# A change to a kernel

A Trainium2 kernel in Tile. Each change is traced through the code before it is run; then its result is given, and at the end why.

## The inputs

The reference program's inputs, by name, type and shape:

~~~text
x: float32 [4, 512, 128, 64]
L0_conv_ln_attn_g: float32 [8192]
L0_conv_ln_attn_b: float32 [8192]
L0_conv_ln_freq_g: float32 [8192]
L0_conv_ln_freq_b: float32 [8192]
L0_conv_ln_time_g: float32 [8192]
L0_conv_ln_time_b: float32 [8192]
L0_conv_Wk: float32 [8192, 64]
L0_conv_Wv: float32 [8192, 64]
L0_conv_Wr: float32 [8192, 64]
L0_conv_Wo: float32 [64, 8192]
L0_conv_w_decay: float32 [64]
L0_conv_freq_W: float32 [64, 64, 3]
L0_conv_freq_b: float32 [64]
L0_conv_time_W: float32 [8192, 1, 3]
L0_conv_time_b: float32 [8192]
L0_conv_time_ln_g: float32 [8192]
L0_conv_time_ln_b: float32 [8192]
L0_conv_ffn_W1: float32 [64, 256]
L0_conv_ffn_b1: float32 [256]
L0_conv_ffn_W2: float32 [256, 64]
L0_conv_ffn_b2: float32 [64]
L1_conv_w_real: float32 [64, 128, 128]
L1_conv_w_imag: float32 [64, 128, 128]
~~~

## The kernel

This version passes the check below.

~~~python
from contextlib import ExitStack
import numpy as np
import concourse.bass as bass
import concourse.tile as tile
from concourse import mybir
from concourse.masks import make_identity
from concourse._compat import with_exitstack
F32 = mybir.dt.float32
AF = mybir.ActivationFunctionType
ALU = mybir.AluOpType
PSUM = bass.MemoryType.PSUM
DRAM = bass.MemoryType.DRAM
P = 128
T = 512
NF = 128
H = 64
D = NF * H
NCH = D // P
SL = 512
NS = D // SL
NPR = NCH // 2
NT = T // P
S = 64
FF = 4 * H
M = 128
KMA = 25
HALO = KMA // 2
MODES = np.concatenate([np.arange(0, M, 2), np.arange(1, M, 2)])
EPS = 1e-5
G1, B1, G2, B2, G3, B3, TB, G4, B4, W0, W1, W2 = range(12)
@with_exitstack
def conv_seq_kernel(
    ctx: ExitStack,
    tc: tile.TileContext,
    x: bass.AP,
    xt: bass.AP,
    vecs: bass.AP,
    wkvr: bass.AP,
    wo: bass.AP,
    wdec: bass.AP,
    wconv: bass.AP,
    fbias: bass.AP,
    w1: bass.AP,
    fb1: bass.AP,
    w2: bass.AP,
    fb2: bass.AP,
    wri: bass.AP,
    dft: bass.AP,
    dfte: bass.AP,
    idft: bass.AP,
    avg: bass.AP,
    avgh: bass.AP,
    out: bass.AP,
):
    B = x.shape[0]
    dram = ctx.enter_context(tc.tile_pool(name="dram", bufs=1, space=DRAM))
    x4 = [dram.tile([T, D], F32, tag=f"x4_{b}", name=f"x4_{b}") for b in range(B)]
    layer0(tc, dram, x, xt, vecs, wkvr, wo, wdec, wconv, fbias, w1, fb1, w2, fb2, x4)
    layer1(tc, x4, wri, dft, dfte, idft, avg, avgh, out)
@with_exitstack
def layer0(ctx, tc, dram, x, xt, vecs, wkvr, wo, wdec, wconv, fbias, w1, fb1, w2, fb2, x4):
    nc = tc.nc
    B = x.shape[0]
    x2d = [dram.tile([NCH, P, T], F32, tag=f"x2_{b}", name=f"x2_{b}") for b in range(B)]
    tod = [dram.tile([NCH, P, T], F32, tag=f"to_{b}", name=f"to_{b}") for b in range(B)]
    cgd = dram.tile([NCH, P], F32, tag="cgd", name="cgd")
    const = ctx.enter_context(tc.tile_pool(name="const", bufs=1))
    fr = ctx.enter_context(tc.tile_pool(name="fr", bufs=3))
    bk = ctx.enter_context(tc.tile_pool(name="bk", bufs=2))
    rowp = ctx.enter_context(tc.tile_pool(name="rowp", bufs=1))
    tiny = ctx.enter_context(tc.tile_pool(name="tiny", bufs=2))
    ps_a = ctx.enter_context(tc.tile_pool(name="ps_a", bufs=1, space=PSUM))
    ps_c = ctx.enter_context(tc.tile_pool(name="ps_c", bufs=1, space=PSUM))
    ps_s = ctx.enter_context(tc.tile_pool(name="ps_s", bufs=1, space=PSUM))
    ps_m = ctx.enter_context(tc.tile_pool(name="ps_m", bufs=1, space=PSUM))
    ps_p = ctx.enter_context(tc.tile_pool(name="ps_p", bufs=1, space=PSUM))
    def two(pool, tag):
        return pool.tile([P, 2, SL], F32, tag=tag, name=tag)
    ident = const.tile([P, P], F32, name="ident")
    make_identity(nc, ident)
    mhalf = const.tile([P, NT], F32, name="mhalf")
    nc.gpsimd.memset(mhalf, -0.5)
    ones = const.tile([P, 32], F32, name="ones")
    nc.gpsimd.memset(ones, 1.0)
    pick = const.tile([P, 2], F32, name="pick")
    nc.gpsimd.memset(pick, 0.0)
    for q in range(4):
        nc.gpsimd.memset(pick[32 * q : 32 * q + 1, q % 2 : q % 2 + 1], 1.0 / D)
    onesd = const.tile([P, 1], F32, name="onesd")
    nc.gpsimd.memset(onesd, 1.0 / D)
    def load(name, src):
        t = const.tile(list(src.shape), F32, name=name)
        nc.scalar.dma_start(t, src)
        return t
    vec = load("vec", vecs)
    wc_sb = load("wc_sb", wconv)
    dec = load("dec", wdec)
    fb_sb = load("fb_sb", fbias)
    w1_sb = load("w1_sb", w1)
    fb1_sb = load("fb1_sb", fb1)
    w2_sb = load("w2_sb", w2)
    fb2_sb = load("fb2_sb", fb2)
    sel = const.tile([P, 2, 2, S], F32, name="sel")
    for k in range(2):
        for i in range(2):
            nc.vector.tensor_copy(sel[:, k, i, :], ident[:, k * S : (k + 1) * S])
    nc.scalar.activation(dec, dec, AF.Exp)
    nc.scalar.activation(dec, dec, AF.Exp, scale=-1.0)
    decb = const.tile([P, T], F32, name="decb")
    nc.vector.tensor_copy(decb, dec.to_broadcast([P, T]))
    cb = const.tile([P, NCH], F32, name="cb")
    cgr = const.tile([P, NCH // 4, P], F32, name="cgr")
    tb_all = const.tile([P, NCH], F32, name="tb_all")
    fix = const.tile([P, NCH, 2], F32, name="fix")
    def prepare():
        cg = tiny.tile([P, NCH], F32, tag="t0", name="cg", bufs=1)
        pc = two(ps_c, "c")
        for k, v in ((0, B2), (1, G2)):
            o = pc[:, k, :]
            nc.tensor.matmul(o[:, 0:NCH], lhsT=wc_sb[:, 0:P], rhs=vec[:, v, :], start=True, stop=True)
            nc.tensor.matmul(
                o[0:H, 1:NCH], lhsT=wc_sb[H:P, P:], rhs=vec[H:P, v, 0 : NCH - 1], start=False, stop=True,
                skip_group_check=True,
            )
            nc.tensor.matmul(
                o[H:P, 0 : NCH - 1], lhsT=wc_sb[0:H, P:], rhs=vec[0:H, v, 1:NCH], start=False, stop=True,
                skip_group_check=True,
            )
        nc.vector.tensor_scalar(cb, pc[:, 0, 0:NCH], fb_sb, None, ALU.add)
        nc.vector.tensor_scalar_mul(cg, pc[:, 1, 0:NCH], -1.0)
        pg = two(ps_c, "c")
        nc.tensor.transpose(pg[0:NCH, 0, 0:P], cg, ident)
        cgt = tiny.tile([NCH, P], F32, tag="cgt", name="cgt", bufs=1)
        nc.vector.tensor_copy(cgt, pg[0:NCH, 0, 0:P])
        nc.scalar.dma_start(cgd, cgt)
        cg4 = cgd.rearrange("(i q) p -> q i p", q=4)
        for q in range(4):
            nc.scalar.dma_start(cgr[32 * q : 32 * q + 1, :, :], cg4[q : q + 1])
        t0 = tiny.tile([P, NCH], F32, tag="t0", name="t0", bufs=1)
        t1 = tiny.tile([P, NCH], F32, tag="t1", name="t1", bufs=1)
        nc.vector.tensor_tensor(t0, vec[:, W0, :], vec[:, B3, :], ALU.mult)
        nc.vector.tensor_tensor(t1, vec[:, W1, :], vec[:, B3, :], ALU.mult)
        nc.vector.tensor_tensor(t1, t1, t0, ALU.add)
        nc.vector.tensor_scalar_mul(fix[:, :, 0], t1, -1.0)
        nc.vector.tensor_scalar_mul(fix[:, :, 1], t0, -1.0)
        nc.vector.tensor_tensor(tb_all, vec[:, W2, :], vec[:, B3, :], ALU.mult)
        nc.vector.tensor_tensor(tb_all, tb_all, t1, ALU.add)
        nc.vector.tensor_tensor(tb_all, tb_all, vec[:, TB, :], ALU.add)
        for k in (W0, W1, W2):
            nc.vector.tensor_tensor(vec[:, k, :], vec[:, k, :], vec[:, G3, :], ALU.mult)
    sums = {}
    def rsqrt(rs, var):
        nc.gpsimd.tensor_scalar(rs, var, EPS, None, ALU.add)
        nc.gpsimd.tensor_tensor(rs, rs, mhalf, ALU.pow)
    def cols(name):
        return tiny.tile([P, NT], F32, tag=name, name=name)
    def spread(ps, col):
        for t in range(NT):
            nc.tensor.matmul(
                ps[:, t * P : (t + 1) * P], lhsT=col[:, t : t + 1].to_broadcast([P, P]), rhs=ident,
                start=True, stop=True,
            )
    def add_up(st, i, pair, squares, first, last):
        for j in range(2):
            for k, src in ((0, pair), (1, squares)):
                q = 2 * j + k
                nc.tensor.matmul(
                    st[32 * q : 32 * q + 32, :], lhsT=ones, rhs=src[:, j, :],
                    start=first, stop=last,
                )
    def finish(st, ps, tag):
        s_sb = rowp.tile([P, SL], F32, tag="s", name="s_sb")
        nc.scalar.copy(s_sb, st)
        pm = ps()
        for t in range(NT):
            nc.tensor.matmul(
                pm[:, 0, 2 * t : 2 * t + 2], lhsT=s_sb[:, t * P : (t + 1) * P], rhs=pick,
                start=True, stop=True,
            )
        me = tiny.tile([P, NT, 2], F32, tag=f"me{tag}", name="me")
        nc.vector.tensor_copy(me.rearrange("p t k -> p (t k)"), pm[:, 0, 0 : 2 * NT])
        return me[:, :, 0], me[:, :, 1]
    def moments(mean, square, tag):
        var, rs, mrs = cols(f"var{tag}"), cols(f"rs{tag}"), cols(f"mrs{tag}")
        nc.vector.tensor_tensor(var, mean, mean, ALU.mult)
        nc.vector.tensor_tensor(var, square, var, ALU.subtract)
        rsqrt(rs, var)
        nc.vector.tensor_tensor(mrs, mean, rs, ALU.mult)
        return rs, mrs
    def rows(ps, a, b, names):
        pb = ps()
        spread(pb[:, 0, :], a)
        spread(pb[:, 1, :], b)
        both = rowp.tile([P, 2, SL], F32, tag=names, name=names)
        nc.scalar.copy(both, pb)
        return both[:, 0, :], both[:, 1, :]
    def pair_of(row):
        return row.unsqueeze(1).to_broadcast([P, 2, SL])
    def load_x(b, i):
        xp = fr.tile([P, 2, SL], F32, tag="xp", name="xp")
        nc.sync.dma_start(xp, xt[b, 2 * i : 2 * i + 2].rearrange("c p t -> p c t"))
        return xp
    def c_bank():
        return two(ps_c, "c")
    attention = {}
    carried = {}
    causal = {}
    free_s = [True]
    def project(b):
        pa = two(ps_m, "m") if b == 1 else two(ps_a, "a")
        if b == 0:
            psum_w = two(ps_m, "m")
            psum_q = ps_p.tile([P, SL], F32, tag="p", name="psum_q")
            st = ps_s.tile([P, SL], F32, tag="s", name="st")
        else:
            stt = rowp.tile([P, NT, NS, 6], F32, tag="stt", name="stt")
        waiting = None
        for i in range(NPR):
            first, last = i == 0, i == NPR - 1
            wq = fr.tile([P, 2, 4 * S + 1], F32, tag="wq", name="wq")
            nc.sync.dma_start(wq[:, :, 0 : 4 * S], wkvr[2 * i : 2 * i + 2].rearrange("c p s -> p c s"))
            xp = load_x(b, i)
            if b == 0:
                nc.gpsimd.memset(wq[:, :, 4 * S :], 1.0)
                for j in range(2):
                    c = 2 * i + j
                    at = dict(start=c == 0, stop=c == NCH - 1)
                    w = wq[:, j, :]
                    nc.tensor.matmul(psum_w[:, 0, 0:2], lhsT=w[:, 0:P], rhs=vec[:, G1 : B1 + 1, c], **at)
                    nc.tensor.matmul(psum_w[0:S, 1, 0:2], lhsT=w[:, P : P + S], rhs=vec[:, G1 : B1 + 1, c], **at)
                    nc.tensor.matmul(psum_q[S:P, 0 : S + 1], lhsT=w[:, P + S : P + 2 * S], rhs=w[:, P + S :], **at)
                sq1 = bk.tile([P, 2, SL], F32, tag="sq", name="sq1", bufs=3)
                nc.scalar.activation(sq1, xp, AF.Square)
                if waiting is not None:
                    add_up(st, *waiting, i == 1, False)
                waiting = i, xp, sq1
            else:
                s, h = i // 2, i % 2 * 2
                xk = fr.tile([P, 2, SL], F32, tag="xk", name="xk", bufs=2)
                nc.sync.dma_start(
                    xk, x[b, h * P : (h + 2) * P, s * SL : (s + 1) * SL].rearrange("(t p) d -> p t d", p=P)
                )
                for t in range(2):
                    nc.vector.bn_stats(stt[:, h + t, s, :], xk[:, t, :])
            for j in range(2):
                w = wq[:, j, 0 : 3 * S]
                nc.vector.tensor_scalar_mul(w, w, vec[:, G1, 2 * i + j : 2 * i + j + 1])
            for j in range(2):
                for k in range(2):
                    nc.tensor.matmul(
                        pa[:, k, :], lhsT=wq[:, j, k * P : (k + 1) * P], rhs=xp[:, j, :],
                        start=first and j == 0, stop=last and j == 1,
                    )
                yield 1.0
        if b == 0:
            add_up(st, *waiting, False, True)
        kvrg = rowp.tile([P, 2, SL], F32, tag="kvrg", name="kvrg")
        nc.scalar.copy(kvrg, pa)
        if b == 0:
            attention[b] = kvrg, st, psum_w, psum_q
        else:
            attention[b] = kvrg, stt
    def attend_and_convolve(b):
        kvrg, *left = attention.pop(b)
        rs, sq = cols("rs1"), cols("sq1")
        mean = cols("mean1")
        var = cols("var1")
        if b == 0:
            st, psum_w, psum_q = left
            m1, s1 = finish(st, c_bank, 1)
            nc.vector.tensor_copy(mean, m1)
            nc.vector.tensor_copy(sq, s1)
            nc.vector.tensor_tensor(var, mean, mean, ALU.mult)
            nc.vector.tensor_tensor(var, sq, var, ALU.subtract)
        else:
            stt, = left
            mv = tiny.tile([P, NT, 2], F32, tag="mv", name="mv")
            for t in range(NT):
                nc.vector.bn_aggr(mv[:, t, :], stt[:, t, :, :])
            nc.vector.tensor_copy(mean, mv[:, :, 0])
            nc.vector.tensor_tensor(sq, mean, mean, ALU.mult)
            nc.vector.tensor_tensor(sq, sq, mv[:, :, 1], ALU.add)
            nc.vector.tensor_copy(var, mv[:, :, 1])
        rsqrt(rs, var)
        if b == 0:
            w_sb = const.tile([P, 2, 2], F32, name="w_sb")
            nc.vector.tensor_copy(w_sb[:, 0, :], psum_w[:, 0, 0:2])
            nc.vector.tensor_copy(w_sb[0:S, 1, :], psum_w[0:S, 1, 0:2])
            pw = two(ps_c, "c")
            for q, (k, n) in enumerate(((0, P), (1, P), (0, S))):
                nc.tensor.matmul(
                    pw[:, 0, 2 * q : 2 * q + 2], lhsT=sel[0:n, k, :, :].rearrange("p i s -> p (i s)"),
                    rhs=w_sb[0:n, q // 2, :], start=True, stop=True,
                )
            gw = sums["gw"] = const.tile([P, 3], F32, name="gw")
            bw = sums["bw"] = const.tile([P, 3], F32, name="bw")
            pw3 = pw[:, 0, 0:6].rearrange("p (q k) -> p q k", k=2)
            nc.vector.tensor_scalar_mul(gw, pw3[:, :, 0], -1.0)
            nc.vector.tensor_copy(bw, pw3[:, :, 1])
            qo = sums["qo"] = const.tile([P, S + 1], F32, name="qo")
            nc.vector.tensor_copy(qo[S:P, 0:S], psum_q[S:P, 0:S])
            nc.vector.tensor_scalar_mul(qo[S:P, S:], psum_q[S:P, S : S + 1], 1.0 / D)
        gw, bw, qo = sums["gw"], sums["bw"], sums["qo"]
        rb, mb = rows(c_bank, rs, mean, "rm")
        yield CHAIN
        pk = two(ps_a, "a")
        for k in range(2):
            nc.tensor.matmul(
                pk[:, k, :], lhsT=sel[:, k, :, :].rearrange("p i s -> p (i s)"), rhs=kvrg[:, 0, :],
                start=True, stop=True,
            )
        kv = fr.tile([P, 2, SL], F32, tag="x1", name="kv")
        for k in range(2):
            nc.vector.scalar_tensor_tensor(kv[:, k, :], mb, gw[:, k : k + 1], pk[:, k, :], ALU.mult, ALU.add)
            nc.vector.tensor_tensor(kv[:, k, :], kv[:, k, :], rb, ALU.mult)
        pr = two(ps_a, "a")
        nc.tensor.matmul(
            pr[:, 0, :], lhsT=sel[0:S, 0, :, :].rearrange("p i s -> p (i s)"), rhs=kvrg[0:S, 1, :],
            start=True, stop=True,
        )
        nc.vector.tensor_scalar(kv[:, 1, :], kv[:, 1, :], bw[:, 1:2], None, ALU.add)
        nc.vector.scalar_tensor_tensor(kv[:, 0, :], kv[:, 0, :], bw[:, 0:1], kv[:, 1, :], ALU.add, ALU.mult)
        yield CHAIN
        state = rowp.tile([P, SL], F32, tag="state", name="state")
        nc.vector.tensor_tensor_scan(state, decb, kv[:, 0, :], 0.0, ALU.mult, ALU.add)
        rg = rowp.tile([P, SL], F32, tag="rg", name="rg")
        nc.vector.scalar_tensor_tensor(rg, mb, gw[:, 2:3], pr[:, 0, :], ALU.mult, ALU.add)
        nc.vector.tensor_tensor(rg, rg, rb, ALU.mult)
        nc.scalar.activation(rg, rg, AF.Sigmoid, bias=bw[:, 2:3])
        rst = rowp.tile([P, SL], F32, tag="rst", name="rst")
        nc.vector.tensor_tensor(rst, rg, state, ALU.mult)
        yield CHAIN
        pq = two(ps_c, "c")
        nc.tensor.matmul(pq[S:P, 0, :], lhsT=qo[S:P, 0:S], rhs=rst[S:P, :], start=True, stop=True)
        hs = rowp.tile([P, SL], F32, tag="rg", name="hs")
        nc.vector.scalar_tensor_tensor(hs[S:P, :], kvrg[S:P, 1, :], 2.0, pq[S:P, 0, :], ALU.mult, ALU.add)
        nc.vector.tensor_tensor(hs[S:P, :], hs[S:P, :], rst[S:P, :], ALU.mult)
        pe = two(ps_a, "a")
        for t in range(NT):
            tt = slice(t * P, (t + 1) * P)
            nc.tensor.matmul(pe[:, 0, t : t + 1], lhsT=rst[S:P, tt], rhs=qo[S:P, S:], start=True, stop=True)
            nc.tensor.matmul(pe[:, 1, t : t + 1], lhsT=hs[S:P, tt], rhs=onesd[S:P, :], start=True, stop=True)
        mean2 = cols("mean2")
        nc.vector.tensor_tensor(mean2, pe[:, 0, 0:NT], mean, ALU.add)
        nc.vector.tensor_tensor(sq, pe[:, 1, 0:NT], sq, ALU.add)
        rs, mrs = moments(mean2, sq, 2)
        rb, mb = rows(c_bank, rs, mrs, "rm")
        yield CHAIN
        st = ps_s.tile([P, SL], F32, tag="s", name="st")
        free_s[0] = False
        x1s, zs, waiting = {}, {}, {}
        def attend(i):
            xp = load_x(b, i)
            wo_sb = fr.tile([P, P], F32, tag="wo", name="wo_sb")
            nc.sync.dma_start(wo_sb, wo[:, i, :])
            at = two(ps_a, "a")
            for j in range(2):
                js = slice(j * S, (j + 1) * S)
                nc.tensor.matmul(at[:, j, :], lhsT=wo_sb[js, :], rhs=rst[js, :], start=True, stop=True)
            x1 = x1s[i] = fr.tile([P, 2, SL], F32, tag="x1", name="x1")
            nc.vector.tensor_tensor(x1, at, xp, ALU.add)
            z = zs[i] = fr.tile([P, 2, SL], F32, tag="z", name="z", bufs=4)
            for j in range(2):
                c = 2 * i + j
                nc.vector.scalar_tensor_tensor(z[:, j, :], x1[:, j, :], vec[:, G2, c : c + 1], rb, ALU.mult, ALU.mult)
        def convolve(i):
            z = zs[i]
            cv = two(ps_m, "m") if b > 0 and i % 2 else c_bank()
            for j in range(2):
                q = (2 * i + j) % 4 * 32
                nc.tensor.matmul(
                    cv[:, j, :], lhsT=cgr[q : q + 1, i // 2, :], rhs=mb[q : q + 1, :], start=True, stop=False
                )
            for j in range(2):
                if 2 * i + j > 0:
                    prev = z[:, 0, :] if j else zs[i - 1][:, 1, :]
                    nc.tensor.matmul(cv[0:H, j, :], lhsT=wc_sb[H:P, P:], rhs=prev[H:P, :], start=False,
                                     stop=False)
                if 2 * i + j < NCH - 1:
                    after = zs[i + 1][:, 0, :] if j else z[:, 1, :]
                    nc.tensor.matmul(cv[H:P, j, :], lhsT=wc_sb[0:H, P:], rhs=after[0:H, :], start=False,
                                     stop=False)
            for j in range(2):
                nc.tensor.matmul(cv[:, j, :], lhsT=wc_sb[:, 0:P], rhs=z[:, j, :], start=False, stop=True)
            for j in range(2):
                c = 2 * i + j
                nc.scalar.activation(cv[:, j, :], cv[:, j, :], AF.Gelu_apprx_tanh, bias=cb[:, c : c + 1])
            x2 = two(bk, "x2")
            nc.vector.tensor_tensor(x2, cv, x1s.pop(i), ALU.add)
            nc.gpsimd.dma_start(x2d[b][2 * i : 2 * i + 2].rearrange("c p t -> p c t"), x2)
            sq2 = bk.tile([P, 2, SL], F32, tag="sq", name="sq2", bufs=3)
            nc.scalar.activation(sq2, x2, AF.Square)
            zs.pop(i - 1, None)
            waiting[i] = x2, sq2
        for i in range(NPR + 3):
            if i > 2:
                add_up(st, i - 3, *waiting.pop(i - 3), i == 3, i == NPR + 2)
            if 1 < i < NPR + 2:
                convolve(i - 2)
                yield 5.0
            if i < NPR:
                attend(i)
            yield 2.0
        mean3, sq3 = finish(st, lambda: two(ps_a, "a"), 3)
        free_s[0] = True
        carried[b] = rows(c_bank, *moments(mean3, sq3, 3), "rm3")
    def fetch(tag, src, b, i):
        t = bk.tile([P, 2, SL + 2], F32, tag=tag, name=tag, bufs=3 if tag == "kx" else 2)[:, :, 0:SL]
        nc.sync.dma_start(t, src[b][2 * i : 2 * i + 2].rearrange("c p t -> p c t"))
        return t
    def convolve_time(b):
        rb, mb = carried.pop(b)
        st = two(ps_a, "a")[:, 0, :] if b == B - 1 else ps_p.tile([P, SL], F32, tag="p", name="st4")
        waiting = {}
        for i in range(NPR + 2):
            if i > 1:
                add_up(st, i - 2, *waiting.pop(i - 2), i == 2, i == NPR + 1)
            if i < NPR:
                x2 = fetch("kx", x2d, b, i)
                xr = two(bk, "kd")
                nc.vector.tensor_tensor(xr, x2, pair_of(rb), ALU.mult)
                xh = bk.tile([P, 2, SL + 2], F32, tag="kh", name="xh")
                nc.gpsimd.memset(xh[:, :, 0:2], 0.0)
                nc.vector.tensor_tensor(xh[:, :, 2:], xr, pair_of(mb), ALU.subtract)
                to = bk.tile([P, 2, SL], F32, tag="k3", name="to", bufs=3)
                for j in range(2):
                    c = slice(2 * i + j, 2 * i + j + 1)
                    nc.scalar.activation(
                        to[:, j, :], xh[:, j, 2:], AF.Identity, bias=tb_all[:, c], scale=vec[:, W2, c]
                    )
                    for k, w in ((1, W1), (0, W0)):
                        nc.vector.scalar_tensor_tensor(
                            to[:, j, :], xh[:, j, k : SL + k], vec[:, w, c], to[:, j, :], ALU.mult, ALU.add
                        )
                cc = slice(2 * i, 2 * i + 2)
                nc.vector.tensor_tensor(to[:, :, 0:2], to[:, :, 0:2], fix[:, cc, :], ALU.add)
                nc.gpsimd.dma_start(tod[b][cc].rearrange("c p t -> p c t"), to)
                sq = bk.tile([P, 2, SL], F32, tag="sq4", name="sq4", bufs=2)
                nc.scalar.activation(sq, to, AF.Square)
                waiting[i] = to, sq
            yield 1.0
        mean, sq = finish(st, c_bank, 4)
        rs, mrs = moments(mean, sq, 4)
        causal[b] = rows(c_bank, rs, mrs, "rm" if b == B - 1 else "rm4")
    def feed_forward(b):
        rb, mb = causal.pop(b)
        def residual(i):
            x2 = fetch("kx", x2d, b, i)
            to = fetch("kh", tod, b, i)
            d = two(bk, "kd")
            nc.vector.tensor_tensor(d, to, pair_of(rb), ALU.mult)
            nc.vector.tensor_tensor(d, d, pair_of(mb), ALU.subtract)
            x3 = bk.tile([P, 2, SL], F32, tag="k3", name="x3", bufs=3)
            for j in range(2):
                c = slice(2 * i + j, 2 * i + j + 1)
                nc.scalar.activation(d[:, j, :], d[:, j, :], AF.Identity, bias=vec[:, B4, c], scale=vec[:, G4, c])
            nc.vector.tensor_tensor(x3, d, x2, ALU.add)
            return x3
        x3s = {0: residual(0)}
        mids, x4s, obs = {}, {}, {}
        def widen(c, m):
            x3 = x3s[c // 2][:, c % 2, :]
            pm = c_bank() if m else two(ps_m, "m")
            for h in range(2):
                hs = slice(h * H, (h + 1) * H)
                nc.tensor.matmul(
                    pm[:, h, :], lhsT=w1_sb[hs, m * P : (m + 1) * P], rhs=x3[hs, :], start=True, stop=True
                )
            mid = mids[c, m] = bk.tile([P, 2, SL], F32, tag="mid", name="mid", bufs=4)
            nc.scalar.activation(mid, pm, AF.Gelu_apprx_tanh, bias=fb1_sb[:, m : m + 1])
        def narrow(c):
            pa = ps_p.tile([P, SL], F32, tag="p", name="pa")
            for m in range(2):
                mid = mids.pop((c, m))
                for h in range(2):
                    nc.tensor.matmul(
                        pa[h * H : (h + 1) * H, :], lhsT=w2_sb[:, m, :], rhs=mid[:, h, :],
                        start=(m == 0), stop=(m == 1),
                    )
            x4t = x4s[c] = bk.tile([P, SL], F32, tag="x4t", name="x4t", bufs=3)
            nc.vector.scalar_tensor_tensor(x4t, pa, fb2_sb, x3s[c // 2][:, c % 2, :], ALU.add, ALU.add)
            if c % 2:
                x3s.pop(c // 2)
        def store(c):
            x4t = x4s.pop(c)
            pool, tag = (ps_s, "s") if free_s[0] else (ps_p, "p")
            pt = pool.tile([P, NT, P], F32, tag=tag, name="pt")
            for t in range(NT):
                nc.tensor.transpose(pt[:, t, :], x4t[:, t * P : (t + 1) * P], ident)
            s = c // 4
            if c % 4 == 0:
                obs[s] = bk.tile([P, NT, SL], F32, tag="ob", name="ob")
            nc.scalar.copy(obs[s][:, :, c % 4 * P : (c % 4 + 1) * P], pt)
            if c % 4 == 3:
                nc.gpsimd.dma_start(
                    x4[b][:, s * SL : (s + 1) * SL].rearrange("(t p) d -> p t d", p=P), obs.pop(s)
                )
        for c in range(NCH + 2):
            if c < NCH:
                widen(c, 0)
                widen(c, 1)
            if c % 2 == 0 and c // 2 + 1 < NPR:
                x3s[c // 2 + 1] = residual(c // 2 + 1)
            yield 2.0
            if 0 < c <= NCH:
                narrow(c - 1)
            if c > 1:
                store(c - 2)
            yield 2.5
    CHAIN = 2.0
    def run(stage, b):
        for weight in stage(b):
            yield weight / whole[stage]
    def in_turn(*pairs):
        at, running = [0.0, 0.0], [None, None]
        def step(k):
            n = int(at[k])
            stage, b = pairs[n][k]
            if running[k] is None:
                if stage in needed and b not in needed[stage]:
                    return False
                running[k] = run(stage, b)
            share = next(running[k], None)
            if share is None:
                running[k] = None
                at[k] = n + 1.0
            else:
                at[k] = min(at[k] + share, n + 0.999)
            return True
        while min(at) < len(pairs):
            n = int(min(at))
            k = 1 if at[1] < at[0] + pairs[n][2] else 0
            if at[k] >= len(pairs) or not step(k):
                step(1 - k)
    def nothing(b):
        yield 1.0
    J, A, C, F = project, attend_and_convolve, convolve_time, feed_forward
    needed = {A: attention, C: carried, F: causal}
    whole = {J: 2.0 * NPR, A: 4 * CHAIN + 7.0 * NPR + 6.0, C: NPR + 2.0, F: 4.5 * (NCH + 2), nothing: 1.0}
    with tc.manual_schedule(engines={nc.tensor.engine}):
        for _ in project(0):
            pass
        prepare()
        in_turn(
            ((A, 0), (J, 1), -0.08),
            ((A, 1), (C, 0), 0.06),
            ((J, 2), (F, 0), 0.06),
            ((A, 2), (C, 1), 0.06),
            ((J, 3), (F, 1), 0.06),
            ((A, 3), (C, 2), 0.06),
            ((C, 3), (F, 2), -0.08),
            ((nothing, 3), (F, 3), 0.0),
        )
@with_exitstack
def layer1(ctx, tc, x4, wri, dft, dfte, idft, avg, avgh, out):
    nc = tc.nc
    B = len(x4)
    CG = 4
    G = 2
    const = ctx.enter_context(tc.tile_pool(name="const1", bufs=1))
    spec = ctx.enter_context(tc.tile_pool(name="spec", bufs=1))
    io = ctx.enter_context(tc.tile_pool(name="io", bufs=2))
    ps = ctx.enter_context(tc.tile_pool(name="ps", bufs=4, space=PSUM))
    def load(name, src):
        t = const.tile(list(src.shape), F32, name=name)
        nc.scalar.dma_start(t, src)
        return t
    dft_sb = load("dft_sb", dft)
    dfte_sb = load("dfte_sb", dfte)
    idft_sb = load("idft_sb", idft)
    avg_sb = load("avg_sb", avg)
    avgh_sb = load("avgh_sb", avgh)
    def bank(tag):
        return ps.tile([P, SL], F32, tag=tag, name=tag)
    def by_c(row):
        return row.rearrange("p (a c l) -> p a l c", c=H, l=2)
    def by_n(row):
        return row.rearrange("p (a l c) -> p a l c", c=H, l=2)
    def evacuate(i, dst, src):
        if i % 2:
            nc.scalar.copy(dst, src)
        else:
            nc.vector.tensor_copy(dst, src)
    def slab(b, s):
        xin = io.tile([P, NT, SL], F32, tag="xin", name="xin", bufs=3)
        nc.sync.dma_start(
            xin, x4[b][:, s * SL : (s + 1) * SL].rearrange("(c p) d -> p c d", p=P)
        )
        return xin
    def transform(b, xf):
        for s in range(NS):
            c = slice(s * SL, (s + 1) * SL)
            xin = slab(b, s)
            edge = io.tile([H, SL], F32, tag="edge", name="edge")
            for r in range(2):
                nc.gpsimd.dma_start(edge[32 * r : 32 * r + HALO, :], x4[b][0:HALO, c])
                nc.gpsimd.dma_start(edge[32 * r + HALO : 32 * r + 2 * HALO, :], x4[b][T - HALO : T, c])
            uv = []
            for op in (ALU.add, ALU.subtract):
                t = io.tile([P, 2, SL], F32, tag=f"uv{len(uv)}", name="uv")
                nc.vector.tensor_tensor(t, xin[:, 0:2, :], xin[:, 2:4, :], op)
                uv.append(t)
            pf = [bank("a"), bank("a")]
            for r in range(2):
                at = slice(32 * r, 32 * r + 2 * HALO)
                for h in range(2):
                    hs = slice(h * H, (h + 1) * H)
                    nc.tensor.matmul(pf[r][hs, :], lhsT=dfte_sb[at, hs], rhs=edge[at, :], start=True, stop=False)
            for r in range(2):
                for i in range(2):
                    for h in range(2):
                        nc.tensor.matmul(
                            pf[r][h * H : (h + 1) * H, :], lhsT=dft_sb[:, h, i, r, :], rhs=uv[h][:, i, :],
                            start=False, stop=(i == 1),
                        )
            for r in range(2):
                nc.scalar.copy(by_c(xf[:, r, c]), by_n(pf[r]))
    def mix(xf):
        xc = xf.rearrange("p b r (a c l) -> p b r a c l", c=H, l=2)
        for g in range(H // CG):
            w = io.tile([P, CG, 3, M], F32, tag="w", name="w")
            nc.sync.dma_start(w[:, :, 0:2, :], wri[:, g * CG : (g + 1) * CG, :, :])
            nc.gpsimd.tensor_scalar(w[:, :, 2, :], w[:, :, 1, :], -1.0, 0.0, ALU.mult, ALU.add)
            for q in range(CG // 2):
                c0 = g * CG + 2 * q
                py = [bank("b"), bank("b")]
                for r in range(2):
                    for j in range(2):
                        o = py[r][:, j * G * NF : (j + 1) * G * NF]
                        nc.tensor.matmul(
                            o, lhsT=w[:, 2 * q + j, r, :], rhs=xc[:, :, 0, :, c0 + j, :], start=True,
                            stop=False,
                        )
                        nc.tensor.matmul(
                            o, lhsT=w[:, 2 * q + j, 2 if r == 0 else 0, :], rhs=xc[:, :, 1, :, c0 + j, :],
                            start=False, stop=True,
                        )
                for r in range(2):
                    for b in range(G):
                        evacuate(
                            b,
                            xc[:, b, r, :, c0 : c0 + 2, :],
                            py[r].rearrange("p (c b a l) -> p b a c l", c=2, b=G, l=2)[:, b],
                        )
    def invert(b, xf):
        halves = {}
        def waves(s):
            c = slice(s * SL, (s + 1) * SL)
            out = []
            for i in range(2):
                eo = [bank("a"), bank("a")]
                for r in range(2):
                    for h in range(2):
                        hs = slice(h * H, (h + 1) * H)
                        nc.tensor.matmul(
                            eo[h], lhsT=idft_sb[hs, r, i, :], rhs=xf[hs, r, c],
                            start=(r == 0), stop=(r == 1),
                        )
                even = io.tile([P, SL], F32, tag="even", name="even")
                nc.scalar.copy(even, eo[0])
                pm = io.tile([P, 2, SL], F32, tag=f"uv{i}", name="pm")
                for k, op in enumerate((ALU.add, ALU.subtract)):
                    nc.vector.tensor_tensor(pm[:, k, :], even, eo[1], op)
                out.append(pm)
            halves[s] = out
        def trends(s):
            c = slice(s * SL, (s + 1) * SL)
            xin = slab(b, s)
            halo = io.tile([P, SL], F32, tag="halo", name="halo")
            for j in range(NT):
                at = 32 * j
                if j > 0:
                    nc.sync.dma_start(halo[at : at + HALO, :], x4[b][j * P - HALO : j * P, c])
                    at += HALO
                if j + 1 < NT:
                    nc.sync.dma_start(halo[at : at + HALO, :], x4[b][(j + 1) * P : (j + 1) * P + HALO, c])
            po = [bank("b") for _ in range(NT)]
            for j in range(NT):
                nc.tensor.matmul(po[j], lhsT=avg_sb[:, j, :], rhs=xin[:, j, :], start=True, stop=False)
            for j in range(NT):
                at = slice(32 * j, 32 * j + (HALO if j in (0, NT - 1) else 2 * HALO))
                nc.tensor.matmul(po[j], lhsT=avgh_sb[at, :], rhs=halo[at, :], start=False, stop=True)
            pm = halves.pop(s)
            for j in range(NT):
                nc.vector.tensor_tensor(by_n(xin[:, j, :]), by_n(po[j]), by_c(pm[j % 2][:, j // 2, :]), ALU.add)
            nc.scalar.dma_start(out[b, :, c].rearrange("(c p) d -> p c d", p=P), xin)
        for s in range(NS + 1):
            if s < NS:
                waves(s)
            if s > 0:
                trends(s - 1)
    with tc.manual_schedule(engines={nc.tensor.engine}):
        for b0 in range(0, B, G):
            xf = spec.tile([P, G, 2, D], F32, tag="xf", name="xf")
            for b in range(G):
                transform(b0 + b, xf[:, b, :, :])
            mix(xf)
            for b in range(G):
                invert(b0 + b, xf[:, b, :, :])
def _constants():
    a = np.zeros((T, T))
    for t in range(T):
        for s in range(t - HALO, t + KMA - HALO):
            a[t, min(max(s, 0), T - 1)] += 1.0 / KMA
    around = np.zeros((T, T))
    for t in range(T):
        for s in range(t - HALO, t + KMA - HALO):
            around[t, s % T] += 1.0 / KMA
    k, n = MODES, np.arange(T)
    angle = 2.0 * np.pi * ((k[:, None] * n[None, :]) % T) / T
    waves = np.stack([np.cos(angle), -np.sin(angle)])
    dft = waves @ (np.eye(T) - around)
    dft = np.stack([dft[:, :H, : T // 2], dft[:, H:, : T // 2]])
    at = np.concatenate([np.arange(HALO), np.arange(T - HALO, T)])
    edge = (waves @ (around - a))[:, :, at]
    dfte = np.zeros((2, 32, M))
    dfte[:, : 2 * HALO] = edge.transpose(0, 2, 1)
    weight = np.where(k == 0, 1.0, 2.0)[:, None] / T
    idft = waves * weight
    idft[1, k == 0] = 0.0
    tiles = [slice(i * P, (i + 1) * P) for i in range(NT)]
    avg = np.stack([a[s, s].T for s in tiles], axis=1)
    avgh = np.zeros((NT, 32, P))
    for j, s in enumerate(tiles):
        at = [t for t in range(s.start - HALO, s.start) if t >= 0]
        at += [t for t in range(s.stop, s.stop + HALO) if t < T]
        avgh[j, : len(at)] = a[s][:, at].T
    c = {
        "dft": dft.transpose(3, 0, 1, 2).reshape(2, P, 2, 2, H).transpose(1, 2, 0, 3, 4),
        "dfte": dfte.reshape(2 * 32, M),
        "idft": idft[:, :, : T // 2].reshape(2, M, 2, P).transpose(1, 0, 2, 3),
        "avg": avg,
        "avgh": avgh.reshape(P, P),
    }
    return {n: v.astype(np.float32) for n, v in c.items()}
def _inputs(x, i):
    def cols(v):
        return v.reshape(NCH, P).T
    time_w = i["time_W"].reshape(D, 3)
    vecs = [i[n] for n in ("ln_attn_g", "ln_attn_b", "ln_freq_g", "ln_freq_b", "ln_time_g")]
    vecs += [i[n] for n in ("ln_time_b", "time_b", "time_ln_g", "time_ln_b")]
    vecs += [time_w[:, k] for k in range(3)]
    wkvr = np.concatenate([i["Wk"], i["Wv"], i["Wr"], i["Wo"].T], axis=1)
    wo = i["Wo"].reshape(S, NPR, 2, P).transpose(2, 0, 1, 3)
    taps = i["freq_W"].transpose(2, 1, 0)
    wconv = np.zeros((P, 3 * H), np.float32)
    for a in range(2):
        for b in range(2):
            wconv[a * H : (a + 1) * H, b * H : (b + 1) * H] = taps[a - b + 1]
    wconv[H:, 2 * H :] = taps[0]
    wconv[:H, 2 * H :] = taps[2]
    b = x.shape[0]
    a = {
        "x": x.reshape(b, T, D),
        "xt": x.reshape(b, T, D).transpose(0, 2, 1).reshape(b, NCH, P, T),
        "vecs": np.stack([cols(v) for v in vecs], axis=1),
        "wkvr": wkvr.reshape(NCH, P, 4 * S),
        "wo": wo.reshape(P, NPR, P),
        "wdec": np.concatenate([i["w_decay"]] * 2)[:, None],
        "wconv": wconv,
        "fbias": np.concatenate([i["freq_b"]] * 2)[:, None],
        "w1": np.concatenate([i["ffn_W1"]] * 2, axis=0),
        "fb1": i["ffn_b1"].reshape(2, P).T,
        "w2": i["ffn_W2"].reshape(2, P, H).transpose(1, 0, 2),
        "fb2": np.concatenate([i["ffn_b2"]] * 2)[:, None],
        "wri": np.stack([i["w_real"], i["w_imag"]], axis=2)[:, MODES][..., MODES].transpose(1, 0, 2, 3),
        **_constants(),
    }
    return {n: np.ascontiguousarray(v) for n, v in a.items()}
def kernel(**inputs):
    import concourse.bacc as _bacc
    from concourse.bass_utils import run_bass_kernel_spmd as _run
    given = {n.split("_conv_", 1)[-1]: np.asarray(v) for n, v in inputs.items()}
    x = given.pop("x")
    arrays = _inputs(x, given)
    nc = _bacc.Bacc("TRN2", target_bir_lowering=False, num_devices=1)
    args = [nc.dram_tensor(f"in_{n}", v.shape, F32, kind="ExternalInput").ap() for n, v in arrays.items()]
    args.append(nc.dram_tensor("out_0", (x.shape[0], T, D), F32, kind="ExternalOutput").ap())
    with tile.TileContext(nc) as tc:
        conv_seq_kernel(tc, *args)
    r = _run(nc, [{f"in_{n}": v for n, v in arrays.items()}], core_ids=[0])
    return r.results[0]["out_0"].reshape(x.shape)
~~~

## The check

Each version is built for the chip and then run in the instruction-level simulator with its race detector on. The run must end, and the outputs must be finite and agree with the reference within bounds. A version can fail by a data race, a semaphore race, a deadlock, NaN or inf, wrong values, a read of memory that it has not written, or a refusal by the build. The simulator fills memory that was never written with NaN and refuses most reads of bytes that still belong to an earlier tile. Tile gives a tile its slot at its first write; tiles of one tag take their slots in the order in which the code first writes them, while other ready work may be reordered; a deadlock over slots is found when the kernel is built. The race detector takes semaphore waits and drains, with what follows from them, as order. Queue order serves between TensorE's matmuls and transposes, except in the row-tile case below; on another engine it does not order a compute instruction's write after an earlier compute instruction's read, whatever the distance. It also counts as data races, when nothing orders them, two engines on one PSUM bank and 32-partition quadrant, reads included; two matmuls from different row tiles of one tiling mode into one bank and quadrant; and two Pool instructions in which different Q7 cores both read or both write the same 16 partitions, the cores being counted from each operand's start partition. A wait on an engine's compute instruction covers its earlier compute instructions. Most reads of SBUF or PSUM bytes last written under another tensor's name are refused, padding included.

## Change 1, to the kernel above

~~~diff
--- before.py
+++ after.py
@@ -168,10 +168,11 @@
                     st[32 * q : 32 * q + 32, :], lhsT=ones, rhs=src[:, j, :],
                     start=first, stop=last,
                 )
-    def finish(st, ps, tag):
+    def finish(st, tag):
         s_sb = rowp.tile([P, SL], F32, tag="s", name="s_sb")
         nc.scalar.copy(s_sb, st)
-        pm = ps()
+        yield CHAIN
+        pm = c_bank()
         for t in range(NT):
             nc.tensor.matmul(
                 pm[:, 0, 2 * t : 2 * t + 2], lhsT=s_sb[:, t * P : (t + 1) * P], rhs=pick,
@@ -202,9 +203,11 @@
         return xp
     def c_bank():
         return two(ps_c, "c")
-    attention = {}
+    projected = {}
+    scanned = {}
     carried = {}
     causal = {}
+    begin = {}
     free_s = [True]
     def project(b):
         pa = two(ps_m, "m") if b == 1 else two(ps_a, "a")
@@ -229,7 +232,7 @@
                     nc.tensor.matmul(psum_w[:, 0, 0:2], lhsT=w[:, 0:P], rhs=vec[:, G1 : B1 + 1, c], **at)
                     nc.tensor.matmul(psum_w[0:S, 1, 0:2], lhsT=w[:, P : P + S], rhs=vec[:, G1 : B1 + 1, c], **at)
                     nc.tensor.matmul(psum_q[S:P, 0 : S + 1], lhsT=w[:, P + S : P + 2 * S], rhs=w[:, P + S :], **at)
-                sq1 = bk.tile([P, 2, SL], F32, tag="sq", name="sq1", bufs=3)
+                sq1 = bk.tile([P, 2, SL], F32, tag="sq", name="sq1")
                 nc.scalar.activation(sq1, xp, AF.Square)
                 if waiting is not None:
                     add_up(st, *waiting, i == 1, False)
@@ -257,17 +260,17 @@
         kvrg = rowp.tile([P, 2, SL], F32, tag="kvrg", name="kvrg")
         nc.scalar.copy(kvrg, pa)
         if b == 0:
-            attention[b] = kvrg, st, psum_w, psum_q
+            projected[b] = kvrg, st, psum_w, psum_q
         else:
-            attention[b] = kvrg, stt
-    def attend_and_convolve(b):
-        kvrg, *left = attention.pop(b)
+            projected[b] = kvrg, stt
+    def scan(b):
+        kvrg, *left = projected.pop(b)
         rs, sq = cols("rs1"), cols("sq1")
         mean = cols("mean1")
         var = cols("var1")
         if b == 0:
             st, psum_w, psum_q = left
-            m1, s1 = finish(st, c_bank, 1)
+            m1, s1 = yield from finish(st, 1)
             nc.vector.tensor_copy(mean, m1)
             nc.vector.tensor_copy(sq, s1)
             nc.vector.tensor_tensor(var, mean, mean, ALU.mult)
@@ -301,7 +304,7 @@
             nc.vector.tensor_copy(qo[S:P, 0:S], psum_q[S:P, 0:S])
             nc.vector.tensor_scalar_mul(qo[S:P, S:], psum_q[S:P, S : S + 1], 1.0 / D)
         gw, bw, qo = sums["gw"], sums["bw"], sums["qo"]
-        rb, mb = rows(c_bank, rs, mean, "rm")
+        rb, mb = rows(c_bank, rs, mean, "rm3")
         yield CHAIN
         pk = two(ps_a, "a")
         for k in range(2):
@@ -309,7 +312,7 @@
                 pk[:, k, :], lhsT=sel[:, k, :, :].rearrange("p i s -> p (i s)"), rhs=kvrg[:, 0, :],
                 start=True, stop=True,
             )
-        kv = fr.tile([P, 2, SL], F32, tag="x1", name="kv")
+        kv = two(fr, "x1") if b == 0 else fr.tile([P, 2, SL], F32, tag="xk", name="kv", bufs=2)
         for k in range(2):
             nc.vector.scalar_tensor_tensor(kv[:, k, :], mb, gw[:, k : k + 1], pk[:, k, :], ALU.mult, ALU.add)
             nc.vector.tensor_tensor(kv[:, k, :], kv[:, k, :], rb, ALU.mult)
@@ -320,14 +323,14 @@
         )
         nc.vector.tensor_scalar(kv[:, 1, :], kv[:, 1, :], bw[:, 1:2], None, ALU.add)
         nc.vector.scalar_tensor_tensor(kv[:, 0, :], kv[:, 0, :], bw[:, 0:1], kv[:, 1, :], ALU.add, ALU.mult)
+        rg = rowp.tile([P, SL], F32, tag="rg", name="rg")
+        nc.vector.scalar_tensor_tensor(rg, mb, gw[:, 2:3], pr[:, 0, :], ALU.mult, ALU.add)
         yield CHAIN
         state = rowp.tile([P, SL], F32, tag="state", name="state")
         nc.vector.tensor_tensor_scan(state, decb, kv[:, 0, :], 0.0, ALU.mult, ALU.add)
-        rg = rowp.tile([P, SL], F32, tag="rg", name="rg")
-        nc.vector.scalar_tensor_tensor(rg, mb, gw[:, 2:3], pr[:, 0, :], ALU.mult, ALU.add)
         nc.vector.tensor_tensor(rg, rg, rb, ALU.mult)
         nc.scalar.activation(rg, rg, AF.Sigmoid, bias=bw[:, 2:3])
-        rst = rowp.tile([P, SL], F32, tag="rst", name="rst")
+        rst = rowp.tile([P, SL], F32, tag="rst", name="rst", bufs=2)
         nc.vector.tensor_tensor(rst, rg, state, ALU.mult)
         yield CHAIN
         pq = two(ps_c, "c")
@@ -344,8 +347,11 @@
         nc.vector.tensor_tensor(mean2, pe[:, 0, 0:NT], mean, ALU.add)
         nc.vector.tensor_tensor(sq, pe[:, 1, 0:NT], sq, ALU.add)
         rs, mrs = moments(mean2, sq, 2)
+        scanned[b] = rst, rs, mrs
+        yield CHAIN
+    def attend_and_convolve(b):
+        rst, rs, mrs = scanned.pop(b)
         rb, mb = rows(c_bank, rs, mrs, "rm")
-        yield CHAIN
         st = ps_s.tile([P, SL], F32, tag="s", name="st")
         free_s[0] = False
         x1s, zs, waiting = {}, {}, {}
@@ -388,28 +394,29 @@
             x2 = two(bk, "x2")
             nc.vector.tensor_tensor(x2, cv, x1s.pop(i), ALU.add)
             nc.gpsimd.dma_start(x2d[b][2 * i : 2 * i + 2].rearrange("c p t -> p c t"), x2)
-            sq2 = bk.tile([P, 2, SL], F32, tag="sq", name="sq2", bufs=3)
+            sq2 = bk.tile([P, 2, SL], F32, tag="sq", name="sq2")
             nc.scalar.activation(sq2, x2, AF.Square)
             zs.pop(i - 1, None)
             waiting[i] = x2, sq2
         for i in range(NPR + 3):
-            if i > 2:
-                add_up(st, i - 3, *waiting.pop(i - 3), i == 3, i == NPR + 2)
+            if i < NPR:
+                attend(i)
+                yield 1.0
             if 1 < i < NPR + 2:
                 convolve(i - 2)
                 yield 5.0
-            if i < NPR:
-                attend(i)
-            yield 2.0
-        mean3, sq3 = finish(st, lambda: two(ps_a, "a"), 3)
-        free_s[0] = True
-        carried[b] = rows(c_bank, *moments(mean3, sq3, 3), "rm3")
+            if i > 2:
+                add_up(st, i - 3, *waiting.pop(i - 3), i == 3, i == NPR + 2)
+                yield 1.0
+        begin[attend_and_convolve], free_s[0] = b + 1, True
+        mean3, sq3 = yield from finish(st, 3)
+        carried[b] = moments(mean3, sq3, 3)
     def fetch(tag, src, b, i):
         t = bk.tile([P, 2, SL + 2], F32, tag=tag, name=tag, bufs=3 if tag == "kx" else 2)[:, :, 0:SL]
         nc.sync.dma_start(t, src[b][2 * i : 2 * i + 2].rearrange("c p t -> p c t"))
         return t
     def convolve_time(b):
-        rb, mb = carried.pop(b)
+        rb, mb = rows(c_bank, *carried.pop(b), "rm" if b == B - 1 else "rm3")
         st = two(ps_a, "a")[:, 0, :] if b == B - 1 else ps_p.tile([P, SL], F32, tag="p", name="st4")
         waiting = {}
         for i in range(NPR + 2):
@@ -433,17 +440,17 @@
                             to[:, j, :], xh[:, j, k : SL + k], vec[:, w, c], to[:, j, :], ALU.mult, ALU.add
                         )
                 cc = slice(2 * i, 2 * i + 2)
-                nc.vector.tensor_tensor(to[:, :, 0:2], to[:, :, 0:2], fix[:, cc, :], ALU.add)
+                nc.gpsimd.tensor_tensor(to[:, :, 0:2], to[:, :, 0:2], fix[:, cc, :], ALU.add)
                 nc.gpsimd.dma_start(tod[b][cc].rearrange("c p t -> p c t"), to)
                 sq = bk.tile([P, 2, SL], F32, tag="sq4", name="sq4", bufs=2)
                 nc.scalar.activation(sq, to, AF.Square)
                 waiting[i] = to, sq
-            yield 1.0
-        mean, sq = finish(st, c_bank, 4)
-        rs, mrs = moments(mean, sq, 4)
-        causal[b] = rows(c_bank, rs, mrs, "rm" if b == B - 1 else "rm4")
+            yield 7.0
+        begin[convolve_time] = b + 1
+        mean, sq = yield from finish(st, 4)
+        causal[b] = moments(mean, sq, 4)
     def feed_forward(b):
-        rb, mb = causal.pop(b)
+        rb, mb = rows(c_bank, *causal.pop(b), "rm4")
         def residual(i):
             x2 = fetch("kx", x2d, b, i)
             to = fetch("kh", tod, b, i)
@@ -507,49 +514,52 @@
             if c > 1:
                 store(c - 2)
             yield 2.5
-    CHAIN = 2.0
-    def run(stage, b):
-        for weight in stage(b):
-            yield weight / whole[stage]
+    CHAIN = 6.0
+    LEAD = 0.12
+    def run(b, *stages):
+        for stage in stages:
+            for weight in stage(b):
+                yield weight
     def in_turn(*pairs):
         at, running = [0.0, 0.0], [None, None]
         def step(k):
             n = int(at[k])
-            stage, b = pairs[n][k]
+            b, whole, *stages = pairs[n][k]
             if running[k] is None:
-                if stage in needed and b not in needed[stage]:
+                first = stages[0]
+                if first in needed and b not in needed[first] or begin.get(first, b) < b:
                     return False
-                running[k] = run(stage, b)
-            share = next(running[k], None)
-            if share is None:
+                running[k] = run(b, *stages)
+            weight = next(running[k], None)
+            if weight is None:
                 running[k] = None
                 at[k] = n + 1.0
             else:
-                at[k] = min(at[k] + share, n + 0.999)
+                at[k] = min(at[k] + weight / whole, n + 0.999)
             return True
         while min(at) < len(pairs):
-            n = int(min(at))
-            k = 1 if at[1] < at[0] + pairs[n][2] else 0
+            k = 1 if at[1] < at[0] + LEAD else 0
             if at[k] >= len(pairs) or not step(k):
                 step(1 - k)
     def nothing(b):
         yield 1.0
-    J, A, C, F = project, attend_and_convolve, convolve_time, feed_forward
-    needed = {A: attention, C: carried, F: causal}
-    whole = {J: 2.0 * NPR, A: 4 * CHAIN + 7.0 * NPR + 6.0, C: NPR + 2.0, F: 4.5 * (NCH + 2), nothing: 1.0}
+    J, Z, A, C, F = project, scan, attend_and_convolve, convolve_time, feed_forward
+    begin.update({A: 0, C: 0})
+    needed = {A: scanned, C: carried, F: causal}
+    j, z, a, c, f = 2.0 * NPR, 4 * CHAIN, 7.0 * NPR + CHAIN, 7.0 * (NPR + 2) + CHAIN, 4.5 * (NCH + 2)
     with tc.manual_schedule(engines={nc.tensor.engine}):
         for _ in project(0):
             pass
         prepare()
         in_turn(
-            ((A, 0), (J, 1), -0.08),
-            ((A, 1), (C, 0), 0.06),
-            ((J, 2), (F, 0), 0.06),
-            ((A, 2), (C, 1), 0.06),
-            ((J, 3), (F, 1), 0.06),
-            ((A, 3), (C, 2), 0.06),
-            ((C, 3), (F, 2), -0.08),
-            ((nothing, 3), (F, 3), 0.0),
+            ((0, z + CHAIN + a, Z, A), (1, j + z, J, Z)),
+            ((0, c, C), (1, a, A)),
+            ((0, f, F), (2, j + z, J, Z)),
+            ((1, c, C), (2, a, A)),
+            ((1, f, F), (3, j + z, J, Z)),
+            ((2, c, C), (3, a, A)),
+            ((2, f, F), (3, c, C)),
+            ((3, f, F), (3, 1.0, nothing)),
         )
 @with_exitstack
 def layer1(ctx, tc, x4, wri, dft, dfte, idft, avg, avgh, out):
~~~

### Trace

1. The hunks, in order.
 - `finish` becomes a generator. It copies `st` to `s_sb` (rowp "s", one slot), yields CHAIN, then runs the `pick` matmuls in `c_bank()`.
 - New dicts `projected`, `scanned`, `begin`. "sq" goes from 3 to 2 slots.
 - `attend_and_convolve` is split into `scan` (Z) and A. Z takes "rm3"; kv sits in "xk" for b>0; `rg` is written before a yield; `rst` gets 2 slots.
 - The A loop is reordered to attend, convolve, add_up. `begin`/`free_s` are set before `finish`.
 - C and F compute their `rows` at their start. The `fix` add moves to gpsimd.
 - `in_turn` gets LEAD=0.12 and new pairs.

2. Python of the schedule. `CHAIN` and `LEAD` are bound before any generator that uses them advances; `project(0)` and `prepare` do not use them. `yield from finish` returns the two slices. For A(1), `begin.get(first, b) < b` reads begin[A], which is 0 until A(0) leaves its loop. Stream 0 keeps running meanwhile, so a False step falls to `step(1 - k)`. In the last pair, stream 1 reaches 8.0; then `at[1] < at[0] + LEAD` is false while at[0]<7.88, and by that point F(3) is already running. No index passes the list.

3. First interleaving. at=[0,0], so J(1) runs first: 11 yields of 1/88 reach 0.125 before Z(0) starts. J(1)'s `pa` is in ps_m "m", one slot, still held by `psum_w` of J(0), whose readers come later in the code. Does TensorE wait for itself? The readers are `nc.vector.tensor_copy(w_sb[:, 0, :], psum_w[:, 0, 0:2])` and its neighbour. Their inputs come from J(0) alone and `w_sb` is a fresh const tile. VectorE is not under the manual schedule, so they can run while the J(1) matmul waits. Neither depends on the `pick` matmuls that precede them in the code. No cycle.

4. `s_sb`, one slot, is now held across a yield. Two finishes open at once could cross.
 - Pair 1: A(1) leaves its loop at 224/230=0.974, copies, and is capped at 0.999. It resumes once at[0] passes 1.879.
 - C(0) copies only after 34·7/244=0.975. A(1)'s `pick` matmuls are therefore issued before C(0)'s copy.
 - A(0)'s finish overlaps only the first part of A(1), C(2)'s only the start of C(3), and C(3)'s only F(2), none of which calls `finish`.
 - `free_s` turns True in the same step as the copy of `st`, and that copy waits on nothing later.

5. A loop, slots. At trip i: attend(i), convolve(i-2), add_up(i-3).
 - x1 (3 slots): x1 #i needs #(i-3), consumed in convolve(i-3) at trip i-1.
 - z (4 slots): z #i needs #(i-4), last read by convolve(i-3), also trip i-1.
 - x2 and sq (2 slots): #k with k=i-2 needs #(k-2), read by add_up(k-2) at trip i-1. Earlier in TensorE order.
 - First trips: i=2 gives convolve(0), which needs z 0 and 1; both exist. Last trip: i=34 adds up 31 with last True, matching `i == NPR + 2`.
 - sq1 in `project(0)`: sq1(i) needs sq1(i-2), added up at trip i-1. Closed.

6. A(1) may start while A(0) waits inside finish. "rm" is rewritten after A(0)'s last read. `st` in ps_s "s" waits for the ScalarE copy already issued. x2/sq of A(0) were released by its last add_up. Carried rs3/mrs3 have two slots each.

7. Z(1) runs beside A(0). Both use ps_a and ps_c.
 - `pk` is drained by VectorE in the same segment.
 - `pr` is drained by `rg`, whose write now precedes the yield, so no `at` tile waits on a consumer behind a later matmul.
 - kv(1) in "xk" needs only bn_stats to have finished.
 - "rg" then `hs`: `rst` reads rg first.
 - rst(1) takes the second slot while A(0) reads rst(0). rst(2) needs A(0) finished, which holds at pair 2. rs2/mrs2 have two slots too.
 - kvrg(1) is written at 0.727, long after Z(0) ended near 0.115.

8. "rm3" is shared by Z and C(0..2). Z(1) ends before C(0) starts, since stream 1 leads. Z(2) begins past 2.72, when at[0] is at least about 2.6 and C(0) is over. C(1) starts at 3 with Z(2) done. Z(3) against C(1) repeats this. C(3) takes "rm" after A(3); "rm4" belongs to F alone, in one stream.

9. PSUM over the pairs. J(2) holds ps_a while C(0) and F(0) use c, p, m and s. A(2) can start beside the tail of F(0): `free_s` goes False, stores use "p", and m tiles are drained at once. C(1)'s st4 takes "p" after F(0), in the same stream. C(3) accumulates in ps_a while F(2) uses p, m, c and s. In these pairs no bank is held by one stream across a yield and needed by the other.

10. xp (3 slots) in J(1) beside A(0): J keeps one xp over one yield of 0.011, while an A trip costs 0.027. At most about one attend falls between, so a slot stays free.

11. C(3) beside F(2) on "k3", 3 slots, is the tight one.
 - C(3) runs 5 steps (to 6.143): T3 and T4 stay live. F(2) starts; X0 takes the third slot and `widen(0)` reads it in that same step. X1 waits.
 - F advances to 6.0303 (after `narrow(0)`), then 6.1434<6.1503, so C step 5 issues add_up(3) and frees T3. X1 gets it before `widen(2)`. Live: T4, X0, X1.
 - `narrow(1)` frees X0 for T5. At F 0.0522, C stands at 0.1721<0.1722, so step 6 frees T4 for X2 before `widen(4)`.
 - Middle: X(n+1) is written at c=2n and first read at c=2n+2, a window of 9/297=0.0303. A C step comes every 7/244=0.0287, so each window holds at least one add_up. add_up(i) itself needs T(i), with T(i-1) already freed. No cycle.
 - End: C's last two steps free the last T tiles, then F is alone: `narrow(2n-1)` frees X(n-1) before `widen(2n+2)`.
 - kx, kh and kd stall only behind k3, in code order, so they add no cycle.

12. The `fix` add on gpsimd. The operands are fp32 SBUF [128,2,2], all from partition 0, so Pool is legal (no PSUM) and each Q7 core stays on its own partitions, as in the `xh` memset. Its inputs come from VectorE; its readers are a Pool-queue DMA, a ScalarE Square and matmuls. The Trainium skill warns that program order is no completion, but Tile records these dependencies and adds the waits.

13. Space: `rst` adds 2 KiB per partition, "sq" gives back 4 KiB. Smaller in all.

14. Weighing. The arithmetic is unchanged and every moved read still has its writer first. The riskiest spots are the "k3" sharing of C(3) with F(2), closed by 0.0287<0.0303 and X0 fitting beside T3 and T4, and `pa` of J(1) waiting on `psum_w`, closed by the independent VectorE copies. No fault was found; the forecast is a pass, with the remaining risk in a slot deadlock.

Verdict before the run: it passes the check (chance of passing: 84 in 100).

### Result

The version passed the check. It also gave the right result on a Trainium2 chip.

## Why change 1 passed

A near version deadlocked:

~~~text
DeadlockException: Deadlock detected!
Tile xh_2860 (needed by I-2861, InstMemset from kernel.py::430) is waiting for a slot of tag 'kh' of pool 'bk' (bufs=2); all of that tag's slots are held by xh_2756, xh_2806.
Tile wo_sb_1246 (needed by I-1247, InstDMACopy from kernel.py::361) is waiting for a slot of tag 'wo' of pool 'fr' (bufs=3); all of that tag's slots are held by wo_sb_1179, wo_sb_1193, wo_sb_1205.
Tile wq_966 (needed by I-967, InstDMACopy from kernel.py::224) is waiting for a slot of tag 'wq' (without tag= or offset=, a tile's tag is its name) of pool 'fr' (bufs=3); all of that tag's slots are held by wq_924, wq_938, wq_952.
[cut]
~~~

From that version to this one:

~~~diff
--- before.py
+++ after.py
@@ -446,5 +446,5 @@
                 nc.scalar.activation(sq, to, AF.Square)
                 waiting[i] = to, sq
-            yield 1.0
+            yield 7.0
         begin[convolve_time] = b + 1
         mean, sq = yield from finish(st, 4)
@@ -547,6 +547,6 @@
     begin.update({A: 0, C: 0})
     needed = {A: scanned, C: carried, F: causal}
-    j, z, a, c, f = 2.0 * NPR, 4 * CHAIN, 7.0 * NPR + CHAIN, NPR + 2.0 + CHAIN, 4.5 * (NCH + 2)
-    with tc.manual_schedule(engines={nc.tensor.engine, nc.vector.engine}):
+    j, z, a, c, f = 2.0 * NPR, 4 * CHAIN, 7.0 * NPR + CHAIN, 7.0 * (NPR + 2) + CHAIN, 4.5 * (NCH + 2)
+    with tc.manual_schedule(engines={nc.tensor.engine}):
         for _ in project(0):
             pass
~~~

The tightest place is the start. With `LEAD = 0.12`, `project(1)` runs 11 yields (11/88 = 0.125) before `scan(0)`, so its `pa` waits for `psum_w`'s "m" slot, ahead of the `pick` matmuls on TensorE. `manual_schedule(engines={nc.tensor.engine})` leaves VectorE free to copy `psum_w` before `me`. With VectorE held too, as in the near version, `me` comes first and needs the `pick` matmuls behind `pa`: a cycle. The message fits, though it does not name this pair: `wq_924`, `wq_938`, `wq_952`, `wq_966` are 14 apart, a b=1 trip's count of tiles and instructions, so `project(1)` likely stuck at once.

The `yield 7.0` and `c` lines guard a second place (alone, not run). At 1/40 per trip, `convolve_time(0)` copies `s_sb` at 34/40 = 0.85, when A(1) stands at 224/230 = 0.974. A(1) then copies, and its `pick` matmuls are issued before C(0)'s, yet its one-slot `s_sb` needs C(0)'s to finish. With 7/244, C(0) copies at 0.975, after A(1)'s picks, issued from 0.879.

The rules (first writes in code order, held engines in code order) come from the checker's description and the code.

The trace in hindsight. The forecast was right, and by the right causes. Step 3 decided it: "VectorE is not under the manual schedule" is exactly what the near version lacks. Step 4 closed the `s_sb` crossing with 0.974, 0.975 and 1.879, which recount correctly. Step 11's 0.0287 against 0.0303, and its 0.1721 against 0.1722, recount too. The pass settles the doubt about a slot deadlock left in step 14; the chip run gave the right result as well. Step 12 rests partly on Tile's recording of dependencies, not on a printed line.

To carry over. When generators interleave stages on a hand-ordered engine, check each one-slot tile held across a yield against the order in which its releasing instructions are issued. Check also which engines the manual schedule holds, since adding VectorE can close a cycle that free reordering avoids.
